# A change to a kernel

A Trainium2 kernel in Tile. Each change is traced through the code before it is run; then its result is given, and at the end why.

## The inputs

From the reference program:

~~~python
kernel_name = 'mk_adj_resnorm_d2_adj_128_bdc0b7'
~~~

The reference program's inputs, by name, type and shape:

~~~text
x: float32 [32, 512, 128]
adj: float32 [512, 512]
L0_gnn_weight_1: float32 [128, 128, 7]
L1_gnn_w3_w: float32 [128, 256]
L1_gnn_w3_b: float32 [128]
L1_gnn_u3_w: float32 [128, 128]
L1_gnn_u3_b: float32 [128]
L1_gnn_w4_w: float32 [128, 256]
L1_gnn_w4_b: float32 [128]
L1_gnn_w5_w: float32 [128, 256]
L1_gnn_w5_b: float32 [128]
L1_gnn_u5_w: float32 [128, 128]
L1_gnn_u5_b: float32 [128]
~~~

## The kernel

This version passes the check below.

~~~python
from contextlib import ExitStack
import concourse.bass as bass
import concourse.tile as tile
from concourse import mybir
from concourse.masks import make_identity
from concourse._compat import with_exitstack
F32 = mybir.dt.float32
AF = mybir.ActivationFunctionType
ALU = mybir.AluOpType
PSUM = bass.MemoryType.PSUM
P = 128
NK = 4
N = NK * P
H = NK // 2
HN = N // 2
WINDOW = 4
STEPS = 5
EPS = 1e-5
class Order:
    def __init__(self):
        self.now = 0.0
        self.tasks = []
        self.count = 0
    def add(self, task, ready=0.0):
        self.tasks.append([ready, self.count, task])
        self.count += 1
    def run(self):
        while self.tasks:
            first = min(self.tasks, key=lambda t: (max(t[0], self.now), t[1]))
            self.now = max(self.now, first[0])
            try:
                cost, wait = next(first[2])
            except StopIteration:
                self.tasks.remove(first)
                continue
            self.now += cost
            first[0] = self.now + wait
@with_exitstack
def gnn_resnorm_kernel(
    ctx: ExitStack,
    tc: tile.TileContext,
    x: bass.AP,
    adjT: bass.AP,
    w0: bass.AP,
    w3: bass.AP,
    w4: bass.AP,
    w5: bass.AP,
    u3: bass.AP,
    u5: bass.AP,
    b3: bass.AP,
    b4: bass.AP,
    b5: bass.AP,
    ub3: bass.AP,
    ub5: bass.AP,
    out: bass.AP,
):
    nc = tc.nc
    NP = x.shape[0] // 2
    const = ctx.enter_context(tc.tile_pool(name="const", bufs=1))
    work = ctx.enter_context(tc.tile_pool(name="work", bufs=4))
    small = ctx.enter_context(tc.tile_pool(name="small", bufs=4))
    psum = ctx.enter_context(tc.tile_pool(name="psum", bufs=8, space=PSUM))
    order = Order()
    def bank(name):
        return psum.tile([P, N], F32, tag="bank", name=name)
    def sb(tag, name, bufs, shape=(P, N)):
        return work.tile(list(shape), F32, tag=tag, name=f"{tag}_{name}", bufs=bufs)
    def load_x(q):
        xg = sb("xg", q, 2, (P, 2, NK, P))
        for b in range(2):
            nc.sync.dma_start(xg[:, b], x[2 * q + b].rearrange("(p k) c -> p k c", k=NK))
        return xg
    x_first = load_x(0)
    at = const.tile([P, NK, N], F32, tag="at", name="at")
    for k in range(NK):
        nc.sync.dma_start(at[:, k], adjT[:, k])
    ident = const.tile([P, P], F32, tag="ident", name="ident")
    make_identity(nc, ident)
    mhalf = const.tile([P, 2 * NK], F32, tag="mhalf", name="mhalf")
    nc.vector.memset(mhalf, -0.5)
    w_raw = sb("raw", "w0", 1, (P, P, 7))
    nc.sync.dma_start(w_raw.rearrange("p o k -> p (o k)"), w0)
    wc = const.tile([P, NK, P], F32, tag="wc", name="wc")
    nc.vector.tensor_tensor(wc[:, 0, :], w_raw[:, :, 0], ident, ALU.add)
    for j in range(1, 4):
        nc.vector.tensor_tensor(wc[:, j, :], w_raw[:, :, j], w_raw[:, :, j + 3], ALU.add)
    def gate_weight(src, name):
        halves = sb("half", name, 3, (P, 2, P))
        nc.sync.dma_start(halves, src.rearrange("(h c) o -> c h o", c=P))
        w = const.tile([P, P], F32, tag=name, name=name)
        nc.vector.tensor_tensor(w, halves[:, 0, :], halves[:, 1, :], ALU.add)
        return w
    def plain(src, name):
        t = const.tile(list(src.shape), F32, tag=name, name=name)
        nc.sync.dma_start(t, src)
        return t
    B11, B12 = at[:, :H, :HN], at[:, :H, HN:]
    B21, B22 = at[:, H:, :HN], at[:, H:, HN:]
    T = const.tile([P, 4, H, HN], F32, tag="T", name="T")
    nc.vector.tensor_tensor(T[:, 0], B12, B11, ALU.subtract)
    nc.vector.tensor_tensor(T[:, 1], B22, T[:, 0], ALU.subtract)
    nc.vector.tensor_tensor(T[:, 2], B22, B12, ALU.subtract)
    nc.vector.tensor_tensor(T[:, 3], B21, T[:, 1], ALU.subtract)
    w3s, w4s, w5s = (gate_weight(s, n) for s, n in ((w3, "w3s"), (w4, "w4s"), (w5, "w5s")))
    u3s, u5s = plain(u3, "u3s"), plain(u5, "u5s")
    b3s, b4s, b5s = plain(b3, "b3s"), plain(b4, "b4s"), plain(b5, "b5s")
    ub3s, ub5s = plain(ub3, "ub3s"), plain(ub5, "ub5s")
    hv_b = const.tile([P, 1], F32, tag="hv_b", name="hv_b")
    nc.vector.tensor_tensor(hv_b, b5s, ub5s, ALU.add)
    at2 = const.tile([P, NK, N], F32, tag="at2", name="at2")
    squared = []
    def square():
        an = sb("an", "", 1, (P, NK, N))
        for km in range(NK):
            ptr = transposed(lambda k: at[:, k, km * P : (km + 1) * P], f"a_{km}")
            nc.scalar.copy(an[:, km, :], ptr)
            yield 0.44, 0.0 if km < NK - 1 else 1.0
        for k in range(NK):
            pq = bank(f"sq_{k}")
            for km in range(NK):
                nc.tensor.matmul(
                    pq,
                    lhsT=an[:, km, k * P : (k + 1) * P],
                    rhs=at[:, km, :],
                    start=(km == 0),
                    stop=(km == NK - 1),
                )
            nc.vector.tensor_copy(at2[:, k, :], pq)
            yield 3.44, 0.0 if k < NK - 1 else 1.0
        squared.append(True)
    def rstd_of(mv, n, name):
        ve = small.tile([P, n], F32, tag=f"ve{n}", name=f"ve_{name}")
        nc.vector.tensor_scalar(ve, mv[:, :, 1], EPS, None, ALU.add)
        rstd = small.tile([P, n], F32, tag=f"rstd{n}", name=f"rstd_{name}")
        nc.gpsimd.tensor_tensor(rstd, ve, mhalf[:, :n], ALU.pow)
        return rstd
    def moments(dst, src, name):
        st = small.tile([P, 6], F32, tag="st", name=f"st_{name}", bufs=8)
        nc.vector.bn_stats(st, src)
        nc.vector.bn_aggr(dst, st)
    def normalise(dst, src, mean, rstd):
        nc.vector.tensor_scalar(dst, src, mean, rstd, ALU.subtract, ALU.mult)
    def transposed(src_of, name):
        ptr = bank(f"ptr_{name}")
        for k in range(NK):
            nc.tensor.transpose(ptr[:, k * P : (k + 1) * P], src_of(k), ident)
        return ptr
    def chunk(k):
        return slice(k * P, (k + 1) * P)
    def block_sums(X, name):
        X11, X12, X21, X22 = X[:, 0, :H], X[:, 0, H:], X[:, 1, :H], X[:, 1, H:]
        S = sb("S", name, 3, (P, 4, H, P))
        nc.gpsimd.tensor_tensor(S[:, 0], X21, X22, ALU.add)
        nc.gpsimd.tensor_tensor(S[:, 1], S[:, 0], X11, ALU.subtract)
        nc.gpsimd.tensor_tensor(S[:, 2], X11, X21, ALU.subtract)
        nc.gpsimd.tensor_tensor(S[:, 3], X12, S[:, 1], ALU.subtract)
        return S
    def adj_product(X, name, m, fill):
        X11, X12, X22 = X[:, 0, :H], X[:, 0, H:], X[:, 1, H:]
        S = block_sums(X, name)
        Q = sb("Q", name, 3, (P, 3, HN))
        pa, pb, pc = (bank(f"p{i}_{name}")[:, :HN] for i in "abc")
        def product(dst, left, right, first, last):
            for k in range(H):
                nc.tensor.matmul(
                    dst,
                    lhsT=left[:, k, :],
                    rhs=right[:, k, :],
                    start=(first and k == 0),
                    stop=(last and k == H - 1),
                    skip_group_check=True,
                )
        product(pa, X11, B11, True, False)
        nc.scalar.copy(Q[:, 0], pa)
        yield 0.86, 0.0
        product(pb, X12, B21, True, True)
        nc.vector.tensor_tensor(m[0][:, :HN], pb, Q[:, 0], ALU.add)
        yield 0.86, 0.2
        product(pa, S[:, 1], T[:, 1], False, False)
        nc.scalar.copy(Q[:, 1], pa)
        yield 0.86, 0.0
        product(pc, S[:, 0], T[:, 0], True, False)
        yield 0.86, 0.0
        yield next(fill), 0.0
        product(pa, S[:, 2], T[:, 2], False, False)
        nc.scalar.copy(Q[:, 2], pa)
        nc.vector.tensor_tensor(m[1][:, HN:], pc, Q[:, 2], ALU.add)
        yield 0.86, 0.0
        yield next(fill), 0.5
        product(pa, X22, T[:, 3], False, True)
        nc.scalar.copy(m[1][:, :HN], pa)
        yield 0.86, 0.6
        product(pc, S[:, 3], B22, False, True)
        nc.vector.tensor_tensor(m[0][:, HN:], pc, Q[:, 1], ALU.add)
        yield 0.86, 0.0
    def last_norm(i, h):
        mv1 = small.tile([P, NK, 2], F32, tag="mv1", name=f"mv1_{i}")
        for k in range(NK):
            moments(mv1[:, k, :], h[:, k, :], f"{i}_{k}")
        rstd1 = rstd_of(mv1, NK, f"1_{i}")
        y = sb("y", i, 2, (P, NK, P))
        for k in range(NK):
            normalise(y[:, k, :], h[:, k, :], mv1[:, k, 0:1], rstd1[:, k : k + 1])
        nc.sync.dma_start(out[i].rearrange("(p k) c -> p k c", k=NK), y)
    def pair(q, xg):
        nm = f"x{q}"
        tT = [sb("tT", f"{q}_{b}", 4) for b in range(2)]
        xT = []
        def x_transposes():
            for b in range(2):
                ptr = transposed(lambda k: xg[:, b, k, :], f"{nm}_{b}")
                xT.append(sb("xT", f"{q}_{b}", 4))
                nc.scalar.copy(xT[b], ptr)
                yield 0.44
        yield from adj_product(xg, nm, tT, x_transposes())
        yield 0.0, 1.2
        U = sb("U", q, 2, (P, NK, 2, P))
        for b in (1, 0):
            pq = bank(f"pq_{q}_{b}")
            for k in range(NK):
                dst = pq[:, chunk(k)]
                nc.tensor.matmul(dst, lhsT=xT[b][:, chunk(k)], rhs=wc[:, 2, :], start=True, stop=False)
                nc.tensor.matmul(dst, lhsT=tT[b][:, chunk(k)], rhs=wc[:, 3, :], start=False, stop=True)
            nc.vector.tensor_copy(U[:, :, b, :], pq.rearrange("p (k o) -> p k o", k=NK))
            yield 1.76, 0.0
        yield 0.0, 1.2
        while not squared:
            yield 0.0, 0.5
        h0 = sb("h0", q, 5, (P, 2, NK, P))
        for half in range(2):
            py = bank(f"py_{q}_{half}").rearrange("p (k b o) -> p k b o", k=H, b=2)
            v = sb("v", f"{q}_{half}", 3, (P, H, 2, P))
            for j in range(H):
                ko = half * H + j
                for k in range(NK):
                    nc.tensor.matmul(
                        py[:, j].rearrange("p b o -> p (b o)"),
                        lhsT=at2[:, k, chunk(ko)],
                        rhs=U[:, k].rearrange("p b o -> p (b o)"),
                        start=(k == 0),
                        stop=False,
                    )
                for b in range(2):
                    for w, src in ((0, xT), (1, tT)):
                        nc.tensor.matmul(
                            py[:, j, b],
                            lhsT=src[b][:, chunk(ko)],
                            rhs=wc[:, w, :],
                            start=False,
                            stop=(b == 1 and w == 1),
                        )
                yield 2.6, 0.0
            nc.scalar.copy(v, py)
            mv = small.tile([P, H * 2, 2], F32, tag="mv0", name=f"mv0_{q}_{half}")
            for j in range(H):
                for b in range(2):
                    moments(mv[:, j * 2 + b, :], v[:, j, b], f"0_{q}_{half}_{j}_{b}")
            rstd = rstd_of(mv, H * 2, f"0_{q}_{half}")
            for j in range(H):
                for b in range(2):
                    i = j * 2 + b
                    normalise(h0[:, b, half * H + j], v[:, j, b], mv[:, i, 0:1], rstd[:, i : i + 1])
        yield 0.0, 7.0
        hT = []
        for b in range(2):
            ptr = transposed(lambda k: h0[:, b, k, :], f"h0_{q}_{b}")
            hT.append(sb("hT", f"{q}_{b}", 11))
            nc.scalar.copy(hT[b], ptr)
            yield 0.44, 0.0
        X = h0
        for s in range(STEPS):
            m = [sb("m", f"{q}_{s}_{b}", 6) for b in range(2)]
            uT = {}
            def u_products():
                for b in (1, 0):
                    pu = bank(f"pu_{q}_{s}_{b}")
                    nc.tensor.matmul(pu, lhsT=u3s, rhs=hT[b], start=True, stop=True)
                    uT[b] = sb("uT", f"{q}_{s}_{b}", 5)
                    nc.scalar.activation(uT[b], pu, AF.Identity, bias=ub3s)
                    yield 0.86
            yield from adj_product(X, f"{q}_{s}", m, u_products())
            X_new = sb("h", f"{q}_{s}", 4, (P, 2, NK, P)) if s < STEPS - 1 else None
            left = []
            for b in (1, 0):
                order.add(gates(q, s, b, m[b], uT[b], hT, X_new, h0, left), order.now + 1.2)
            while len(left) < 2:
                yield 0.0, 0.5
            yield 0.0, max(0.0, max(left) - order.now)
            X = X_new
    def gates(q, s, b, mT, uT, hT, X_new, h0, left):
        nm = f"{q}_{s}_{b}"
        h = hT[b]
        pr = bank(f"pr_{nm}")
        nc.tensor.matmul(pr, lhsT=w4s, rhs=mT, start=True, stop=True)
        nc.vector.scalar_tensor_tensor(pr, pr, b4s, uT, ALU.add, ALU.add)
        nc.scalar.activation(pr, pr, AF.Sigmoid)
        rh = sb("rh", nm, 4)
        nc.vector.tensor_tensor(rh, pr, h, ALU.mult)
        yield 0.86, 0.0
        pz = bank(f"pz_{nm}")
        nc.tensor.matmul(pz, lhsT=w3s, rhs=mT, start=True, stop=True)
        nc.vector.scalar_tensor_tensor(pz, pz, b3s, uT, ALU.add, ALU.add)
        z = sb("z", nm, 4)
        nc.scalar.activation(z, pz, AF.Sigmoid)
        yield 0.86, 0.0
        ph = bank(f"ph_{nm}")
        nc.tensor.matmul(ph, lhsT=w5s, rhs=mT, start=True, stop=False)
        yield 0.86, 2.5
        nc.tensor.matmul(ph, lhsT=u5s, rhs=rh, start=False, stop=True)
        nc.scalar.activation(ph, ph, AF.Tanh, bias=hv_b)
        nc.vector.tensor_tensor(ph, ph, h, ALU.subtract)
        nc.vector.tensor_tensor(ph, ph, z, ALU.mult)
        h_new = sb("hT", nm, 11)
        nc.vector.tensor_tensor(h_new, ph, h, ALU.add)
        hT[b] = h_new
        yield 0.86, 5.0
        ptr = transposed(lambda k: h_new[:, chunk(k)], f"h_{nm}")
        if X_new is not None:
            nc.scalar.copy(X_new[:, b].rearrange("p k c -> p (k c)"), ptr)
        else:
            hf = sb("hf", nm, 2, (P, NK, P))
            nc.vector.tensor_tensor(
                hf.rearrange("p k c -> p (k c)"), ptr, h0[:, b].rearrange("p k c -> p (k c)"), ALU.add
            )
            last_norm(2 * q + b, hf)
        left.append(order.now + 0.44 + 1.5)
        yield 0.44, 0.0
    def pairs(first):
        for q in range(first, NP, WINDOW):
            yield from pair(q, x_first if q == 0 else load_x(q))
    for first in range(WINDOW):
        order.add(pairs(first), first * 2.0)
        if first == 0:
            order.add(square(), 7.0)
    order.run()
def kernel(
    x,
    adj,
    L0_gnn_weight_1,
    L1_gnn_w3_w,
    L1_gnn_w3_b,
    L1_gnn_u3_w,
    L1_gnn_u3_b,
    L1_gnn_w4_w,
    L1_gnn_w4_b,
    L1_gnn_w5_w,
    L1_gnn_w5_b,
    L1_gnn_u5_w,
    L1_gnn_u5_b,
):
    import numpy as np
    import concourse.bacc as bacc
    from concourse.bass_utils import run_bass_kernel_spmd
    x = np.asarray(x)
    adjT = np.asarray(adj).reshape(P, NK, P, NK).transpose(2, 3, 1, 0).reshape(P, NK, N)
    ins = [
        ("x", x),
        ("adjT", adjT),
        ("w0", np.asarray(L0_gnn_weight_1).reshape(P, P * 7)),
        ("w3", np.asarray(L1_gnn_w3_w).T),
        ("w4", np.asarray(L1_gnn_w4_w).T),
        ("w5", np.asarray(L1_gnn_w5_w).T),
        ("u3", np.asarray(L1_gnn_u3_w).T),
        ("u5", np.asarray(L1_gnn_u5_w).T),
        ("b3", np.asarray(L1_gnn_w3_b).reshape(P, 1)),
        ("b4", np.asarray(L1_gnn_w4_b).reshape(P, 1)),
        ("b5", np.asarray(L1_gnn_w5_b).reshape(P, 1)),
        ("ub3", np.asarray(L1_gnn_u3_b).reshape(P, 1)),
        ("ub5", np.asarray(L1_gnn_u5_b).reshape(P, 1)),
    ]
    nc = bacc.Bacc("TRN2", target_bir_lowering=False, num_devices=1)
    arrays, args = {}, []
    for name, a in ins:
        a = np.ascontiguousarray(a)
        arrays[f"in_{name}"] = a
        args.append(
            nc.dram_tensor(f"in_{name}", a.shape, mybir.dt.from_np(a.dtype), kind="ExternalInput").ap()
        )
    args.append(nc.dram_tensor("out_0", x.shape, F32, kind="ExternalOutput").ap())
    with tile.TileContext(nc) as tc:
        gnn_resnorm_kernel(tc, *args)
    r = run_bass_kernel_spmd(nc, [arrays], core_ids=[0])
    return r.results[0]["out_0"]
~~~

## The check

Each version is built for the chip and then run in the instruction-level simulator with its race detector on. The run must end, and the outputs must be finite and agree with the reference within bounds. A version can fail by a data race, a semaphore race, a deadlock, NaN or inf, wrong values, a read of memory that it has not written, or a refusal by the build. The simulator fills memory that was never written with NaN and refuses most reads of bytes that still belong to an earlier tile. Tile gives a tile its slot at its first write; tiles of one tag take their slots in the order in which the code first writes them, while other ready work may be reordered; a deadlock over slots is found when the kernel is built.

## Change 1, to the kernel above

~~~diff
--- before.py
+++ after.py
@@ -10,6 +10,8 @@
 PSUM = bass.MemoryType.PSUM
 P = 128
 NK = 4
+R = 32
+NR = P // R
 N = NK * P
 H = NK // 2
 HN = N // 2
@@ -17,13 +19,21 @@
 STEPS = 5
 EPS = 1e-5
 class Order:
-    def __init__(self):
+    def __init__(self, **buffers):
+        self.left = buffers
         self.now = 0.0
         self.tasks = []
         self.count = 0
     def add(self, task, ready=0.0):
         self.tasks.append([ready, self.count, task])
         self.count += 1
+    def take(self, **want):
+        while any(self.left[tag] < n for tag, n in want.items()):
+            yield 0.0, 0.3
+        self.free(**{tag: -n for tag, n in want.items()})
+    def free(self, **have):
+        for tag, n in have.items():
+            self.left[tag] += n
     def run(self):
         while self.tasks:
             first = min(self.tasks, key=lambda t: (max(t[0], self.now), t[1]))
@@ -60,32 +70,60 @@
     work = ctx.enter_context(tc.tile_pool(name="work", bufs=4))
     small = ctx.enter_context(tc.tile_pool(name="small", bufs=4))
     psum = ctx.enter_context(tc.tile_pool(name="psum", bufs=8, space=PSUM))
-    order = Order()
+    dram = ctx.enter_context(tc.tile_pool(name="dram", bufs=8, space=bass.MemoryType.DRAM))
+    bufs = dict(xg=2, xT=8, tT=4, U=2, h0=5, hT=11, h=4, m=6, uT=5, rh=4, z=4, S=3, Q=3, v=6, hf=2, y=2)
+    order = Order(bank=5, adj=2, **bufs)
     def bank(name):
         return psum.tile([P, N], F32, tag="bank", name=name)
-    def sb(tag, name, bufs, shape=(P, N)):
-        return work.tile(list(shape), F32, tag=tag, name=f"{tag}_{name}", bufs=bufs)
+    def sb(tag, name, shape=(P, N)):
+        return work.tile(list(shape), F32, tag=tag, name=f"{tag}_{name}", bufs=bufs[tag])
+    def turn(src, dst, name):
+        v = sb("v", name)
+        nc.vector.transpose(v.rearrange("p (r l k) -> p r k l", r=NR, k=NK), src)
+        d = dram.tile([NR, R, NR, P], F32, tag="d", name=f"d_{name}", bufs=8)
+        for g in range(NR):
+            nc.sync.dma_start(
+                d[:, :, g, :].rearrange("r l f -> l r f"),
+                v[g * R : (g + 1) * R, :].rearrange("l (r f) -> l r f", r=NR),
+            )
+        nc.sync.dma_start(dst, d.rearrange("r l g f -> (r l) (g f)"))
+    def turn_nodes(src, dst, name):
+        turn(src.rearrange("p k (s d) -> p s k d", d=R), dst, name)
+    def chunk(cols, k):
+        return cols.rearrange("p (n k) -> p n k", k=NK)[:, :, k]
     def load_x(q):
-        xg = sb("xg", q, 2, (P, 2, NK, P))
+        xg = sb("xg", q, shape=(P, 2, NK, P))
         for b in range(2):
             nc.sync.dma_start(xg[:, b], x[2 * q + b].rearrange("(p k) c -> p k c", k=NK))
         return xg
+    def turn_x(q, xg):
+        xT = [sb("xT", f"{q}_{b}") for b in range(2)]
+        for b in range(2):
+            turn_nodes(xg[:, b], xT[b], f"x_{q}_{b}")
+        return xT
     x_first = load_x(0)
+    at_in = [sb("hT", f"at_{k}") for k in range(NK)]
     at = const.tile([P, NK, N], F32, tag="at", name="at")
+    order.free(hT=-NK)
     for k in range(NK):
-        nc.sync.dma_start(at[:, k], adjT[:, k])
+        nc.sync.dma_start(at_in[k], adjT[:, k])
     ident = const.tile([P, P], F32, tag="ident", name="ident")
     make_identity(nc, ident)
     mhalf = const.tile([P, 2 * NK], F32, tag="mhalf", name="mhalf")
     nc.vector.memset(mhalf, -0.5)
-    w_raw = sb("raw", "w0", 1, (P, P, 7))
+    for k in range(NK):
+        nc.scalar.copy(
+            at[:, k].rearrange("p (n k) -> p k n", k=NK),
+            at_in[k].rearrange("p (k n) -> p k n", k=NK),
+        )
+    w_raw = sb("h", "w0", shape=(P, P, 7))
     nc.sync.dma_start(w_raw.rearrange("p o k -> p (o k)"), w0)
     wc = const.tile([P, NK, P], F32, tag="wc", name="wc")
     nc.vector.tensor_tensor(wc[:, 0, :], w_raw[:, :, 0], ident, ALU.add)
     for j in range(1, 4):
         nc.vector.tensor_tensor(wc[:, j, :], w_raw[:, :, j], w_raw[:, :, j + 3], ALU.add)
     def gate_weight(src, name):
-        halves = sb("half", name, 3, (P, 2, P))
+        halves = sb("rh", name, shape=(P, 2, P))
         nc.sync.dma_start(halves, src.rearrange("(h c) o -> c h o", c=P))
         w = const.tile([P, P], F32, tag=name, name=name)
         nc.vector.tensor_tensor(w, halves[:, 0, :], halves[:, 1, :], ALU.add)
@@ -110,23 +148,27 @@
     at2 = const.tile([P, NK, N], F32, tag="at2", name="at2")
     squared = []
     def square():
-        an = sb("an", "", 1, (P, NK, N))
+        yield from order.take(m=NK)
+        an = [sb("m", f"an_{km}") for km in range(NK)]
         for km in range(NK):
-            ptr = transposed(lambda k: at[:, k, km * P : (km + 1) * P], f"a_{km}")
-            nc.scalar.copy(an[:, km, :], ptr)
+            ptr = bank(f"ptr_a_{km}")
+            for k in range(NK):
+                nc.tensor.transpose(ptr[:, k * P : (k + 1) * P], at_in[k][:, km * P : (km + 1) * P], ident)
+            nc.scalar.copy(an[km], ptr)
             yield 0.44, 0.0 if km < NK - 1 else 1.0
         for k in range(NK):
             pq = bank(f"sq_{k}")
             for km in range(NK):
                 nc.tensor.matmul(
                     pq,
-                    lhsT=an[:, km, k * P : (k + 1) * P],
-                    rhs=at[:, km, :],
+                    lhsT=an[km][:, k * P : (k + 1) * P],
+                    rhs=at_in[km],
                     start=(km == 0),
                     stop=(km == NK - 1),
                 )
             nc.vector.tensor_copy(at2[:, k, :], pq)
             yield 3.44, 0.0 if k < NK - 1 else 1.0
+        order.free(m=NK, hT=NK)
         squared.append(True)
     def rstd_of(mv, n, name):
         ve = small.tile([P, n], F32, tag=f"ve{n}", name=f"ve_{name}")
@@ -140,25 +182,18 @@
         nc.vector.bn_aggr(dst, st)
     def normalise(dst, src, mean, rstd):
         nc.vector.tensor_scalar(dst, src, mean, rstd, ALU.subtract, ALU.mult)
-    def transposed(src_of, name):
-        ptr = bank(f"ptr_{name}")
-        for k in range(NK):
-            nc.tensor.transpose(ptr[:, k * P : (k + 1) * P], src_of(k), ident)
-        return ptr
-    def chunk(k):
-        return slice(k * P, (k + 1) * P)
-    def block_sums(X, name):
-        X11, X12, X21, X22 = X[:, 0, :H], X[:, 0, H:], X[:, 1, :H], X[:, 1, H:]
-        S = sb("S", name, 3, (P, 4, H, P))
+    def block_sums(X11, X12, X21, X22, name):
+        S = sb("S", name, (P, 4, H, P))
         nc.gpsimd.tensor_tensor(S[:, 0], X21, X22, ALU.add)
         nc.gpsimd.tensor_tensor(S[:, 1], S[:, 0], X11, ALU.subtract)
         nc.gpsimd.tensor_tensor(S[:, 2], X11, X21, ALU.subtract)
         nc.gpsimd.tensor_tensor(S[:, 3], X12, S[:, 1], ALU.subtract)
         return S
     def adj_product(X, name, m, fill):
-        X11, X12, X22 = X[:, 0, :H], X[:, 0, H:], X[:, 1, H:]
-        S = block_sums(X, name)
-        Q = sb("Q", name, 3, (P, 3, HN))
+        yield from order.take(adj=1, bank=2)
+        X11, X12, X21, X22 = (X[:, b, h : h + H] for b in range(2) for h in (0, H))
+        S = block_sums(X11, X12, X21, X22, name)
+        Q = sb("Q", name, (P, 3, HN))
         pa, pb, pc = (bank(f"p{i}_{name}")[:, :HN] for i in "abc")
         def product(dst, left, right, first, last):
             for k in range(H):
@@ -181,61 +216,65 @@
         yield 0.86, 0.0
         product(pc, S[:, 0], T[:, 0], True, False)
         yield 0.86, 0.0
-        yield next(fill), 0.0
+        yield next(fill, 0.0), 0.0
         product(pa, S[:, 2], T[:, 2], False, False)
         nc.scalar.copy(Q[:, 2], pa)
         nc.vector.tensor_tensor(m[1][:, HN:], pc, Q[:, 2], ALU.add)
         yield 0.86, 0.0
-        yield next(fill), 0.5
+        yield next(fill, 0.0), 0.5
         product(pa, X22, T[:, 3], False, True)
         nc.scalar.copy(m[1][:, :HN], pa)
         yield 0.86, 0.6
         product(pc, S[:, 3], B22, False, True)
         nc.vector.tensor_tensor(m[0][:, HN:], pc, Q[:, 1], ALU.add)
-        yield 0.86, 0.0
-    def last_norm(i, h):
+        order.free(adj=1, bank=2)
+        yield 0.86, 0.0
+    def last_norm(i, X, h0):
+        h = sb("hf", i, (P, NK, P))
+        nc.gpsimd.tensor_tensor(h, X, h0, ALU.add)
         mv1 = small.tile([P, NK, 2], F32, tag="mv1", name=f"mv1_{i}")
         for k in range(NK):
             moments(mv1[:, k, :], h[:, k, :], f"{i}_{k}")
         rstd1 = rstd_of(mv1, NK, f"1_{i}")
-        y = sb("y", i, 2, (P, NK, P))
+        y = sb("y", i, (P, NK, P))
         for k in range(NK):
             normalise(y[:, k, :], h[:, k, :], mv1[:, k, 0:1], rstd1[:, k : k + 1])
         nc.sync.dma_start(out[i].rearrange("(p k) c -> p k c", k=NK), y)
-    def pair(q, xg):
-        nm = f"x{q}"
-        tT = [sb("tT", f"{q}_{b}", 4) for b in range(2)]
-        xT = []
-        def x_transposes():
-            for b in range(2):
-                ptr = transposed(lambda k: xg[:, b, k, :], f"{nm}_{b}")
-                xT.append(sb("xT", f"{q}_{b}", 4))
-                nc.scalar.copy(xT[b], ptr)
-                yield 0.44
-        yield from adj_product(xg, nm, tT, x_transposes())
+    def pair(q):
+        yield from order.take(xg=1, xT=2)
+        xg = x_first if q == 0 else load_x(q)
+        xT = turn_x(q, xg)
+        if q >= WINDOW:
+            yield 0.0, 4.0
+        yield from order.take(tT=2)
+        tT = [sb("tT", f"{q}_{b}") for b in range(2)]
+        yield from adj_product(xg, f"x{q}", tT, iter(()))
+        order.free(xg=1)
         yield 0.0, 1.2
-        U = sb("U", q, 2, (P, NK, 2, P))
+        yield from order.take(U=1)
+        U = sb("U", q, shape=(P, NK, 2, P))
         for b in (1, 0):
             pq = bank(f"pq_{q}_{b}")
             for k in range(NK):
-                dst = pq[:, chunk(k)]
-                nc.tensor.matmul(dst, lhsT=xT[b][:, chunk(k)], rhs=wc[:, 2, :], start=True, stop=False)
-                nc.tensor.matmul(dst, lhsT=tT[b][:, chunk(k)], rhs=wc[:, 3, :], start=False, stop=True)
+                dst = pq[:, k * P : (k + 1) * P]
+                nc.tensor.matmul(dst, lhsT=chunk(xT[b], k), rhs=wc[:, 2, :], start=True, stop=False)
+                nc.tensor.matmul(dst, lhsT=chunk(tT[b], k), rhs=wc[:, 3, :], start=False, stop=True)
             nc.vector.tensor_copy(U[:, :, b, :], pq.rearrange("p (k o) -> p k o", k=NK))
             yield 1.76, 0.0
         yield 0.0, 1.2
         while not squared:
             yield 0.0, 0.5
-        h0 = sb("h0", q, 5, (P, 2, NK, P))
+        yield from order.take(h0=1, bank=1)
+        h0 = sb("h0", q, shape=(P, 2, NK, P))
         for half in range(2):
             py = bank(f"py_{q}_{half}").rearrange("p (k b o) -> p k b o", k=H, b=2)
-            v = sb("v", f"{q}_{half}", 3, (P, H, 2, P))
+            v = sb("v", f"y{q}_{half}", (P, H, 2, P))
             for j in range(H):
                 ko = half * H + j
                 for k in range(NK):
                     nc.tensor.matmul(
                         py[:, j].rearrange("p b o -> p (b o)"),
-                        lhsT=at2[:, k, chunk(ko)],
+                        lhsT=at2[:, k, ko * P : (ko + 1) * P],
                         rhs=U[:, k].rearrange("p b o -> p (b o)"),
                         start=(k == 0),
                         stop=False,
@@ -244,7 +283,7 @@
                     for w, src in ((0, xT), (1, tT)):
                         nc.tensor.matmul(
                             py[:, j, b],
-                            lhsT=src[b][:, chunk(ko)],
+                            lhsT=chunk(src[b], ko),
                             rhs=wc[:, w, :],
                             start=False,
                             stop=(b == 1 and w == 1),
@@ -260,29 +299,35 @@
                 for b in range(2):
                     i = j * 2 + b
                     normalise(h0[:, b, half * H + j], v[:, j, b], mv[:, i, 0:1], rstd[:, i : i + 1])
+        order.free(bank=1, xT=2, tT=2, U=1)
+        yield from order.take(hT=3)
+        order.free(hT=1)
+        hT = [sb("hT", f"{q}_{b}") for b in range(2)]
+        for b in range(2):
+            turn_nodes(h0[:, b], hT[b], f"h0_{q}_{b}")
         yield 0.0, 7.0
-        hT = []
-        for b in range(2):
-            ptr = transposed(lambda k: h0[:, b, k, :], f"h0_{q}_{b}")
-            hT.append(sb("hT", f"{q}_{b}", 11))
-            nc.scalar.copy(hT[b], ptr)
-            yield 0.44, 0.0
         X = h0
         for s in range(STEPS):
-            m = [sb("m", f"{q}_{s}_{b}", 6) for b in range(2)]
+            yield from order.take(m=2, uT=2)
+            m = [sb("m", f"{q}_{s}_{b}") for b in range(2)]
             uT = {}
             def u_products():
                 for b in (1, 0):
                     pu = bank(f"pu_{q}_{s}_{b}")
                     nc.tensor.matmul(pu, lhsT=u3s, rhs=hT[b], start=True, stop=True)
-                    uT[b] = sb("uT", f"{q}_{s}_{b}", 5)
+                    uT[b] = sb("uT", f"{q}_{s}_{b}")
                     nc.scalar.activation(uT[b], pu, AF.Identity, bias=ub3s)
                     yield 0.86
             yield from adj_product(X, f"{q}_{s}", m, u_products())
-            X_new = sb("h", f"{q}_{s}", 4, (P, 2, NK, P)) if s < STEPS - 1 else None
+            if s > 0:
+                order.free(h=1)
+            yield from order.take(h=1)
+            X_new = sb("h", f"{q}_{s}", shape=(P, 2, P, NK)).rearrange("p b c k -> p b k c")
             left = []
             for b in (1, 0):
                 order.add(gates(q, s, b, m[b], uT[b], hT, X_new, h0, left), order.now + 1.2)
+            if s == STEPS - 1:
+                break
             while len(left) < 2:
                 yield 0.0, 0.5
             yield 0.0, max(0.0, max(left) - order.now)
@@ -290,46 +335,51 @@
     def gates(q, s, b, mT, uT, hT, X_new, h0, left):
         nm = f"{q}_{s}_{b}"
         h = hT[b]
+        yield from order.take(rh=1, z=1, bank=1)
         pr = bank(f"pr_{nm}")
         nc.tensor.matmul(pr, lhsT=w4s, rhs=mT, start=True, stop=True)
         nc.vector.scalar_tensor_tensor(pr, pr, b4s, uT, ALU.add, ALU.add)
         nc.scalar.activation(pr, pr, AF.Sigmoid)
-        rh = sb("rh", nm, 4)
+        rh = sb("rh", nm)
         nc.vector.tensor_tensor(rh, pr, h, ALU.mult)
         yield 0.86, 0.0
         pz = bank(f"pz_{nm}")
         nc.tensor.matmul(pz, lhsT=w3s, rhs=mT, start=True, stop=True)
         nc.vector.scalar_tensor_tensor(pz, pz, b3s, uT, ALU.add, ALU.add)
-        z = sb("z", nm, 4)
+        z = sb("z", nm)
         nc.scalar.activation(z, pz, AF.Sigmoid)
+        order.free(uT=1)
         yield 0.86, 0.0
         ph = bank(f"ph_{nm}")
         nc.tensor.matmul(ph, lhsT=w5s, rhs=mT, start=True, stop=False)
+        order.free(m=1)
         yield 0.86, 2.5
+        yield from order.take(hT=1)
         nc.tensor.matmul(ph, lhsT=u5s, rhs=rh, start=False, stop=True)
         nc.scalar.activation(ph, ph, AF.Tanh, bias=hv_b)
         nc.vector.tensor_tensor(ph, ph, h, ALU.subtract)
         nc.vector.tensor_tensor(ph, ph, z, ALU.mult)
-        h_new = sb("hT", nm, 11)
+        h_new = sb("hT", nm)
         nc.vector.tensor_tensor(h_new, ph, h, ALU.add)
         hT[b] = h_new
-        yield 0.86, 5.0
-        ptr = transposed(lambda k: h_new[:, chunk(k)], f"h_{nm}")
-        if X_new is not None:
-            nc.scalar.copy(X_new[:, b].rearrange("p k c -> p (k c)"), ptr)
-        else:
-            hf = sb("hf", nm, 2, (P, NK, P))
-            nc.vector.tensor_tensor(
-                hf.rearrange("p k c -> p (k c)"), ptr, h0[:, b].rearrange("p k c -> p (k c)"), ALU.add
-            )
-            last_norm(2 * q + b, hf)
-        left.append(order.now + 0.44 + 1.5)
-        yield 0.44, 0.0
+        order.free(rh=1, z=1, bank=1, hT=1)
+        turn(
+            h_new.rearrange("p (r l k) -> p r k l", l=R, k=NK),
+            X_new[:, b].rearrange("p k c -> p (c k)"),
+            nm,
+        )
+        if s == STEPS - 1:
+            last_norm(2 * q + b, X_new[:, b], h0[:, b])
+            order.free(hT=1)
+            if left:
+                order.free(h=1, h0=1)
+        left.append(order.now + 0.86 + 12.0)
+        yield 0.86, 0.0
     def pairs(first):
         for q in range(first, NP, WINDOW):
-            yield from pair(q, x_first if q == 0 else load_x(q))
+            yield from pair(q)
     for first in range(WINDOW):
-        order.add(pairs(first), first * 2.0)
+        order.add(pairs(first), first * 10.0)
         if first == 0:
             order.add(square(), 7.0)
     order.run()
~~~

### Trace

1. Hunks in order.
- Constants `R = 32`, `NR = 4`. `Order` gains token counts with `take`/`free`.
- New DRAM pool, a `bufs` table for all work tags, `sb` without a bufs argument, and new `turn`, `turn_nodes`, `chunk` and `turn_x`.
- `adjT` lands in four `hT` tiles `at_in`; `at` is a column-permuted copy. `w_raw` moves to tag `h`, `halves` to `rh`.
- `square` uses four `m` tiles and `at_in`. `transposed` goes.
- `adj_product` takes `adj=1, bank=2`. `last_norm` adds `h0` on gpsimd.
- `pair` and `gates` take and free tokens. The PE transposes of x, `h0` and `h_new` become `turn`, and `X_new` is stored as (P, 2, P, NK).
- Start times become `first * 10.0`.

2. Space, work tags in bytes per partition: xg 8192, xT 16384, tT 8192, U 8192, h0 20480, hT 22528, h 16384, m 12288, uT 10240, rh 8192, z 8192, S 12288, Q 9216, v 12288, hf 4096, y 4096. Sum 181248. Const: at, T and at2 24576, ident 512, mhalf 32, wc 2048, five weights 2560, six biases padded 192, total 29920. Small: about 768. Total 211936 against about 212,800. The passing code's work sum, with raw 3584, half 3072, an 8192, xT 8192 and v 6144, is 181760, which is 512 more. The new total is smaller than one that builds. `w_raw` needs 3584 bytes of a 4096-byte `h` slot, and `halves` 1024 of 2048.

3. Does `turn_nodes` give a true transpose? The Trainium skill's Vector page says the DVE transposes independent 32×32 blocks only. Input order is (s, k, d), output order (r, k, l). For partition group g: `v[32g+a, 128s+4b+k] = x[32g+b, k, 32s+a]`. The four DMAs give `d[r,l,g,f] = v[32g+l, 128r+f]`. The last DMA gives `dst[32r+l, 128g+f]`; with f = 4b+k this is channel 32r+l of node 4(32g+b)+k. Columns are in natural node order. Trial: channel 33, node 130 has r=1, l=1, g=1, f=2, so it comes from `v[33, 130]`, i.e. `x[32, 2, 33]`: node 4·32+2=130, channel 33. It agrees.

4. Does the other `turn` match `X_new`? The source is `h_new` viewed as (r, k, l). `v[32g+a, 128r+4b+k] = h_new[32g+b, 128r+4a+k]`. After DRAM, `dst[32r+l, 128g+4b+k] = h_new[channel 32g+b, node 4(32r+l)+k]`, so the free position is 4c+k. The destination is `X_new[:, b].rearrange("p k c -> p (c k)")` over storage (P, 2, P, NK), which is contiguous at 4c+k. Partition p and index k name node 4p+k, as `xg` does. Closed.

5. Are column orders consistent? `adjT` columns are (k_i, p_i). The scalar copy writes `at` position 4n+k from input position 128k+n, so `at` has natural columns and `tT`, `m` do too. `T` is built after it. `xT`, `hT`, `uT`, `rh` and `z` are natural as well. `chunk(cols, k)` picks 4n+k, giving output partition n, chunk k, as `U` and `h0` need. `square` works wholly on `at_in` with the old order, so `at2[:, k, ko * P : ...]` still matches. The four quadrants come out of the generator as (0,0), (0,H), (1,0), (1,H), the old X11, X12, X21, X22.

6. Who writes the bytes? `v` is filled over all r, k, l; the four g slices fill `d`; the last DMA fills all 128 partitions and 512 columns of `dst`. No NaN gap. The DMA page warns that DMAs on one queue do not order each other, so the read of `d` must wait for four completions. `d` is a pool tile, so its accesses are tracked and semaphores generated. Partitions are stepped in dim 0 only: `v[g * R : (g + 1) * R, :]` as l, then (r f).

7. Operand legality: the transpose has three free dims on each side, fp32 SBUF to SBUF, one input, sizes multiples of 32. The Trainium skill does not say whether fp32 with a strided output is barred; it gives both dims ÷32 as the condition. The gpsimd operands are all SBUF: `X_new` and `h0` in `last_norm`, where a PSUM input was formerly read by vector. The matmul stationary operand has step 4 within a partition, and dim 0 steps one row.

8. Does PSUM overflow? Tokens allow 5 banks held over yields: two `adj_product` at 2 (pa, pc) plus one, or mixtures with `py` and `ph`. `pb`, `pu`, `pq`, `pr`, `pz`, `ptr` and `sq` are written and last read with no yield between. Live in code order is at most 5+1 of 8. pa, pb and pc are three banks against two tokens, but pb is one of those short ones.

9. Slot counts for `hT`, 11. `at_in` holds 4 with `order.free(hT=-NK)`, returned after `square`. A pair takes 3 and returns 1, keeping 2. A gate takes 1, writes `h_new` and returns 1 after the old `h` is last read; the last gates return one more each after `turn`. Per pair the net is 0. With `h0=5`, at most 5 pairs hold 10, leaving one for a gate to move on.

10. `h`, 4: step 0 takes one. Steps 1 to 4 free the old X after its `adj_product` and take again. The last is freed by the second gate, since `left` is empty for the first and holds one entry for the second. `h0` goes with it, after the last read in `last_norm`. `w_raw` is dead before any. `m`: two taken, one freed per gate after the `w5s` matmul; `square` takes 4 of 6 and pairs reach steps only after `squared`. `uT`: freed after the pz add reads it. `rh` and `z`: freed after their last reads. `S` and `Q`: at most 2 live of 3. `v`, `hf`, `y` and `d` have no yield in their life. `xg`, `xT`, `tT` and `U` have tokens equal to slots. Live tiles never exceed slots in code order, so the code order itself is a feasible schedule.

11. Can tokens lock in a circle? A pair waiting for `h` holds m=2, uT=2. With `m=6` and `uT=5` at most two such pairs exist. Two waiters leave at most three holders for four `h`, so one is served. One waiter with four holders makes five pairs; only four generators exist, so one holder is past `break` and its gates need only rh, z, bank and hT. Gates wait for `hT`, which step 9 leaves. `adj_product` takes nothing after its start, so its banks return. A pair waiting for hT=3 has at most 4 others with 8, and 11-8=3. No circle.

12. Python details: `next(fill, 0.0)` survives `iter(())` for the x product. Each `sb` tag is in `bufs`. `Order(**buffers)` copies the dictionary, so slot counts do not shift. Tile names differ: `v_x_0_0`, `v_y0_0`, `v_h0_0_0`, `v_0_0_0`.

13. Weighing: no fault was met. The riskiest new access is the DRAM bounce in `turn`, closed by `d` being one pool tile and by the index check of steps 3 and 4. What remains open is builder acceptance of the strided fp32 vector transpose and tracking of the DRAM tile. The forecast is a pass.

Verdict before the run: it passes the check (chance of passing: 80 in 100).

### Result

The version passed the check.

## Why change 1 passed

A near version deadlocked:

~~~text
DeadlockException: Deadlock detected!
Tile xg_6_2144 (needed by I-2145, InstDMACopy from kernel.py::88) is waiting for a slot of tag 'xg' of pool 'work' (bufs=2); all of that tag's slots are held by xg_4_2029, xg_5_2091.
If the tiles on a line above must be live at the same time, raise bufs= for their tag or give some of them another tag.
  line 398, in kernel: with tile.TileContext(nc) as tc:
~~~

From that version to this one (the hunks that bear on the fault; 14 others are left out):

~~~diff
--- before.py
+++ after.py
@@ -27,4 +28,11 @@
         self.tasks.append([ready, self.count, task])
         self.count += 1
+    def take(self, **want):
+        while any(self.left[tag] < n for tag, n in want.items()):
+            yield 0.0, 0.3
+        self.free(**{tag: -n for tag, n in want.items()})
+    def free(self, **have):
+        for tag, n in have.items():
+            self.left[tag] += n
     def run(self):
         while self.tasks:
@@ -64,11 +72,12 @@
     psum = ctx.enter_context(tc.tile_pool(name="psum", bufs=8, space=PSUM))
     dram = ctx.enter_context(tc.tile_pool(name="dram", bufs=8, space=bass.MemoryType.DRAM))
-    order = Order()
+    bufs = dict(xg=2, xT=8, tT=4, U=2, h0=5, hT=11, h=4, m=6, uT=5, rh=4, z=4, S=3, Q=3, v=6, hf=2, y=2)
+    order = Order(bank=5, adj=2, **bufs)
     def bank(name):
         return psum.tile([P, N], F32, tag="bank", name=name)
-    def sb(tag, name, bufs, shape=(P, N)):
-        return work.tile(list(shape), F32, tag=tag, name=f"{tag}_{name}", bufs=bufs)
+    def sb(tag, name, shape=(P, N)):
+        return work.tile(list(shape), F32, tag=tag, name=f"{tag}_{name}", bufs=bufs[tag])
     def turn(src, dst, name):
-        v = sb("v", name, 6)
+        v = sb("v", name)
         nc.vector.transpose(v.rearrange("p (r l k) -> p r k l", r=NR, k=NK), src)
         d = dram.tile([NR, R, NR, P], F32, tag="d", name=f"d_{name}", bufs=8)
@@ -223,13 +237,21 @@
             moments(mv1[:, k, :], h[:, k, :], f"{i}_{k}")
         rstd1 = rstd_of(mv1, NK, f"1_{i}")
-        y = sb("y", i, 2, (P, NK, P))
+        y = sb("y", i, (P, NK, P))
         for k in range(NK):
             normalise(y[:, k, :], h[:, k, :], mv1[:, k, 0:1], rstd1[:, k : k + 1])
         nc.sync.dma_start(out[i].rearrange("(p k) c -> p k c", k=NK), y)
-    def pair(q, xg, xT, ahead):
-        tT = [sb("tT", f"{q}_{b}", 4) for b in range(2)]
+    def pair(q):
+        yield from order.take(xg=1, xT=2)
+        xg = x_first if q == 0 else load_x(q)
+        xT = turn_x(q, xg)
+        if q >= WINDOW:
+            yield 0.0, 4.0
+        yield from order.take(tT=2)
+        tT = [sb("tT", f"{q}_{b}") for b in range(2)]
         yield from adj_product(xg, f"x{q}", tT, iter(()))
+        order.free(xg=1)
         yield 0.0, 1.2
-        U = sb("U", q, 2, (P, NK, 2, P))
+        yield from order.take(U=1)
+        U = sb("U", q, shape=(P, NK, 2, P))
         for b in (1, 0):
             pq = bank(f"pq_{q}_{b}")
@@ -289,14 +316,17 @@
                     pu = bank(f"pu_{q}_{s}_{b}")
                     nc.tensor.matmul(pu, lhsT=u3s, rhs=hT[b], start=True, stop=True)
-                    uT[b] = sb("uT", f"{q}_{s}_{b}", 5)
+                    uT[b] = sb("uT", f"{q}_{s}_{b}")
                     nc.scalar.activation(uT[b], pu, AF.Identity, bias=ub3s)
                     yield 0.86
             yield from adj_product(X, f"{q}_{s}", m, u_products())
-            X_new = sb("h", f"{q}_{s}", 4, (P, 2, P, NK)).rearrange("p b c k -> p b k c")
-            if s == STEPS - 2:
-                ahead()
+            if s > 0:
+                order.free(h=1)
+            yield from order.take(h=1)
+            X_new = sb("h", f"{q}_{s}", shape=(P, 2, P, NK)).rearrange("p b c k -> p b k c")
             left = []
             for b in (1, 0):
                 order.add(gates(q, s, b, m[b], uT[b], hT, X_new, h0, left), order.now + 1.2)
+            if s == STEPS - 1:
+                break
             while len(left) < 2:
                 yield 0.0, 0.5
@@ -336,17 +371,14 @@
         if s == STEPS - 1:
             last_norm(2 * q + b, X_new[:, b], h0[:, b])
+            order.free(hT=1)
+            if left:
+                order.free(h=1, h0=1)
         left.append(order.now + 0.86 + 12.0)
         yield 0.86, 0.0
     def pairs(first):
-        inputs = {}
-        def ahead(q):
-            if q < NP:
-                xg = x_first if q == 0 else load_x(q)
-                inputs[q] = xg, turn_x(q, xg)
-        ahead(first)
         for q in range(first, NP, WINDOW):
-            yield from pair(q, *inputs.pop(q), lambda: ahead(q + WINDOW))
+            yield from pair(q)
     for first in range(WINDOW):
-        order.add(pairs(first), first * 2.0)
+        order.add(pairs(first), first * 10.0)
         if first == 0:
             order.add(square(), 7.0)
~~~

The rule comes from the code, the check's text and the message: one tag's tiles are first written in code order, so a tile must not be written in code while all its slots hold tiles whose last reads come later and sit behind work ordered after that write. The place most easily broken is `xg`, two slots for four interleaved pair generators.

In the near version `ahead()` ran at `s == STEPS - 2`, calling `load_x` and `turn_x` for `q + WINDOW`. The prefetched `xg` is read again only in the next pair's `adj_product`, after the present pair ends. Pairs 0, 1 and 2 can each reach that point first, giving `xg_4`, `xg_5`, then `xg_6`. The message shows this: `xg_6_2144` waits while `xg_4_2029` and `xg_5_2091` hold both slots. Which later instruction blocked their readers is not printed; likely they sat behind work ordered after the third load.

Here `yield from order.take(xg=1, xT=2)` precedes `load_x(q)`, and `order.free(xg=1)` follows `adj_product`, whose last X read is `product(pa, X22, ...)`. A third generator yields before writing its load, so at most two `xg` tiles are live in code order. The same bookkeeping covers `xT`, `tT`, `U`, `h0`, `hT`, `h`, `m`, `uT`, `rh` and `z`. The failed build gave no program for a chip.

The trace in hindsight. The forecast was right. Step 10 decided it, with "`xg`, `xT`, `tT` and `U` have tokens equal to slots", backed by steps 9 and 11, which show that the waiting loops over `hT` and `h` always end. The sums of step 2 recount to 181248, 29920, 768 and 211936 bytes. Steps 6 and 7 rested on unprinted builder behaviour: tracking of the DRAM tile `d`, and acceptance of the strided fp32 `nc.vector.transpose`. The pass settles both for the build and the simulator; on a chip they are not run. Step 10 could have named where `load_x` stands relative to its `take`.

To carry over. When interleaved generators prefetch into a tag with fewer slots than generators, find each tile's last read in code order and check that a count taken before the first write and returned after that read bounds the live tiles. Then check that no holder waits for a count only another waiter can return.
